# A change to a kernel

A Trainium2 kernel in raw Bass. Each change is traced through the code before it is run; then its result is given, and at the end why.

## The inputs

From the reference program:

~~~python
kernel_name = 'mk_flamingo_gated_d1_seqx_r2_793fd1'
~~~

The reference program's inputs, by name, type and shape:

~~~text
x: float32 [4, 1024, 1024]
ctx_1024: float32 [4, 1024, 512]
g_xattn: float32 [1]
g_ffn: float32 [1]
L0_xattn_in_proj_w: float32 [1024, 512]
L0_xattn_conv_w: float32 [1024, 4]
L0_xattn_conv_b: float32 [1024]
L0_xattn_x_proj_w: float32 [64, 1024]
L0_xattn_dt_proj_w: float32 [1024, 32]
L0_xattn_dt_proj_b: float32 [1024]
L0_xattn_A_log: float32 [1024, 16]
L0_xattn_D: float32 [1024]
L0_ffn_gate_w: float32 [32, 1024]
L0_ffn_gate_bias: float32 [32]
L0_ffn_w1: float32 [32, 1024, 512]
L0_ffn_w2: float32 [32, 512, 1024]
L0_ffn_w3: float32 [32, 1024, 512]
L0_ffn_shared_gate: float32 [1024, 1024]
L0_ffn_shared_up: float32 [1024, 1024]
L0_ffn_shared_down: float32 [1024, 1024]
~~~

## The kernel

This version passes the check below. Parts that the changes do not touch are left out, as marked.

~~~python
from contextlib import ExitStack
import concourse.bass as bass
from concourse import mybir
P = 128
B, L, DM = 4, 1024, 512
DI, NST, DR, DC = 1024, 16, 32, 4
H, F, FS = 1024, 512, 1024
NE, TOPK, NG, TG = 32, 4, 4, 2
CAP = 2 * (2 * 512 * TOPK // NE)
NT = B * L
SCALE, EPS = 2.0, 1e-5
ET = DI // P
KD = DM // P
KH = H // P
# ... lines 15 to 17 left out
HB = 512
# ... lines 19 to 23 left out
TB = 32
NC = L // TB
GN = 4
NH = NST // 2
BAND = 8
ROW = NC * NH
SKEW = 2 * BAND * ROW + ROW
# ... lines 31 to 37 left out
def after(eng, sem, value):
    if isinstance(value, int):
        if value > 0:
            eng.wait_ge(sem, value)
    else:
        assert value.min_val > 0
        eng.wait_ge(sem, value)
# ... lines 45 to 61 left out
class Steps:
    def __init__(self, eng, sem, per):
        self.eng, self.sem, self.per, self.n, self.turn = eng, sem, per, 0, 0
# ... lines 65 to 70 left out
    def then(self, ins, gate=None):
# ... lines 72 to 74 left out
        if gate is not None:
            self.eng.sem_inc(gate, 1)
def inverse_root(st, dve, y, var, tmp):
    st.then(dve.tensor_scalar(tmp[:, 0:1], var, EPS, None, ALU.add))
    st.then(dve.tensor_scalar(tmp[:, 1:2].bitcast(I32), tmp[:, 0:1].bitcast(I32), 1, None, ALU.arith_shift_right))
    st.then(dve.tensor_scalar(y.bitcast(I32), tmp[:, 1:2].bitcast(I32), -1.0, float(0x5F3759DF), ALU.mult, ALU.add))
    for _ in range(NEWTON):
        st.then(dve.scalar_tensor_tensor(out=tmp[:, 1:2], in0=y, scalar=y, in1=tmp[:, 0:1], op0=ALU.mult, op1=ALU.mult))
        st.then(dve.tensor_scalar(tmp[:, 1:2], tmp[:, 1:2], -0.5, 1.5, ALU.mult, ALU.add))
        st.then(dve.tensor_tensor(y, y, tmp[:, 1:2], ALU.mult))
def inverse_roots(st, dve, y, var, tmp):
    st.then(dve.tensor_scalar(tmp[:, 0, :], var, EPS, None, ALU.add))
    st.then(dve.tensor_scalar(tmp[:, 1, :].bitcast(I32), tmp[:, 0, :].bitcast(I32), 1, None, ALU.arith_shift_right))
    st.then(dve.tensor_scalar(y.bitcast(I32), tmp[:, 1, :].bitcast(I32), -1.0, float(0x5F3759DF), ALU.mult, ALU.add))
    for _ in range(NEWTON):
        st.then(dve.tensor_tensor(tmp[:, 1, :], y, y, ALU.mult))
        st.then(dve.tensor_tensor(tmp[:, 1, :], tmp[:, 1, :], tmp[:, 0, :], ALU.mult))
        st.then(dve.tensor_scalar(tmp[:, 1, :], tmp[:, 1, :], -0.5, 1.5, ALU.mult, ALU.add))
        st.then(dve.tensor_tensor(y, y, tmp[:, 1, :], ALU.mult))
def mamba_inputs(nc, io, dr):
# ... lines 95 to 102 stand in the diff
        conv_w = sb("conv_w", [P, ET, DC])
        conv_b = sb("conv_b", [P, ET])
        dt_b = sb("dt_b", [P, ET])
        a_neg = sb("a_neg", [P, ET, NST + 1])
        ident = sb("ident1", [P, P])
        ctxT = sb("ctxT", [P, 2, KD, L])
        u = sb("u", [P, 2, ET, L])
        xd = sb("xd", [DR + 2 * NST, L])
        xds = sb("xd_split", [P, L], F32R)
        ebuf = sb("ebuf", [P, SR, L])
        rbuf = sb("rbuf", [P, SR, L])
# ... lines 114 to 127 stand in the diff
        psV = ctx.enter_context(nc.psum_tensor("psV", [P, L], F32))
        psW = ctx.enter_context(nc.psum_tensor("psD", [P, L], F32))
        psD = psW[0:DR + 2 * NST]
        vT = psV[:].rearrange("p (t c) -> p t c", c=P)
# ... lines 132 to 138 stand in the diff
        s_u = sem("p1_u_ready")
        s_xp = sem("p1_xproj_done")
        s_xd = sem("p1_xd_ready")
        s_xdhi = sem("p1_xd_heads")
# ... lines 143 to 149 stand in the diff
        s_exp = sem("p1_exp_done")
        s_ln = sem("p1_ln_done")
        s_cs = sem("p1_correction_steps")
        s_cor = sem("p1_correction")
        s_lc = sem("p1_log1p")
        s_dl = sem("p1_delta")
        s_du = sem("p1_du")
        s_dutr = sem("p1_du_transposed")
        s_duhi = sem("p1_du_heads")
        s_dulo = sem("p1_du_rests")
# ... lines 160 to 177 stand in the diff
        s_btz = sem("p1_b_bands_zero")
        s_zero = sem("p1_zero")
        s_a = sem("p1_a")
# ... lines 181 to 184 left out
        def steps(body):
            for s in range(Q + DUT + 1):
                body(s)
# ... lines 188 to 195 stand in the diff
            return u[:, (q // ET) % 2, q % ET, start:start + size]
        def times_u(eng, q):
# ... lines 198 to 211 stand in the diff
            ctx_src = io["ctxT"].rearrange("b (k p) l -> b p k l", p=P)
            sp.dma_start(w_in[:, :, 0:HB], w_src[:, :, 0:HB]).then_inc(s_first, 16)
            sp.dma_start(ctxT[:, 0, :, 0:HB], ctx_src[0][:, :, 0:HB]).then_inc(s_first, 16)
            for dst, src in ((w_x[:], io["w_x"].rearrange("(t p) k -> p t k", p=P)),
                             *((w_dt[k * DR:(k + 1) * DR], io["w_dt"]) for k in range(P // DR)),
                             (conv_w[:], io["conv_w"].rearrange("(t p) k -> p t k", p=P)),
# ... lines 218 to 287 stand in the diff
            sp.wait_ge(s_ast, 16)
            sp.wait_ge(s_cst, 16 * B)
            sp.wait_ge(s_btst, 4 * P // TB * 16 * B)
            for s in s_ust:
# ... lines 292 to 308 stand in the diff
                    after(pe, s_conv, q - 1)
                for k in range(KD):
                    mm = pe.matmul(psX[q % 2][:, hb * HB:(hb + 1) * HB], w_in[:, k, et * P:(et + 1) * P],
                                   ctxT[:, b % 2, k, hb * HB:(hb + 1) * HB], start=(k == 0), stop=(k == KD - 1))
                if hb:
                    mm.then_inc(s_psx, 1)
            def dt_proj(q):
                et = q % ET
                if et == 0:
                    pe.wait_ge(s_xdhi, 2 * (q // ET + 1))
# ... lines 319 to 335 stand in the diff
                pe.wait_ge(s_u, q + 1)
                if q % ET == 0:
                    after(pe, s_xd, q // ET)
                    after(pe, s_xdlo, 2 * (q // ET))
                for hb in range(2):
# ... lines 341 to 388 stand in the diff
        @block.scalar
        def _(act):
            act.wait_ge(s_w, 16 * 10)
            act.activation(w_dts[:], w_dt, ACT.Copy).then_inc(s_wdhi, 1)
            act.activation(a_neg[:, :, 0:NST], a_neg[:, :, 0:NST], ACT.Exp).then_inc(s_a, 1)
            def low_rank(b):
# ... lines 395 to 397 left out
                after(act, s_dt, b * ET)
                for k in range(2):
                    act.activation(xds[k * DR:(k + 1) * DR, :], psD[0:DR, :], ACT.Copy).then_inc(s_xdhi, 1)
# ... lines 401 to 421 stand in the diff
                after(act, s_dulo, q)
                act.activation(duT[:, 0], du_bank(q), ACT.Copy).then_inc(s_duhi, 1)
            def softplus(q):
                et = q % ET
# ... lines 426 to 436 stand in the diff
                    act.wait_ge(s_abs, q + 1)
                    for e in (q - 1, q):
                        act.activation(ebuf[:, e % SR, :], ebuf[:, e % SR, :], ACT.Exp, scale=-1.0).then_inc(s_exp, 1)
            def log_pair(q):
                if q % 2:
                    act.wait_ge(s_exp, q + 1)
                    after(act, s_dl, q - SR + 1)
# ... lines 444 to 460 stand in the diff
        @block.vector
        def _(dve):
            dve.memset(zero[:], 0.0).then_inc(s_zero, 1)
# ... lines 464 to 486 stand in the diff
                dve.wait_ge(s_psx, q + 1)
                after(dve, s_ust[q % (2 * ET)], (q // (2 * ET)) * 16)
                after(dve, s_du, q - 2 * ET + 1)
                cv.start(q)
                cv.then(dve.tensor_scalar(u_at(q), px[:, :], conv_w[:, et, DC - 1:DC], conv_b[:, et:et + 1],
                                          ALU.mult, ALU.add))
                for k in range(1, DC):
                    ins = dve.scalar_tensor_tensor(out=u_at(q, k, L - k), in0=px[:, 0:L - k],
                                                   scalar=conv_w[:, et, DC - 1 - k:DC - k], in1=u_at(q, k, L - k),
                                                   op0=ALU.mult, op1=ALU.add)
                    if k < DC - 1:
                        cv.then(ins)
                    else:
                        ins.then_inc(s_conv, 1)
                cv.end()
            def correction(q):
# ... lines 503 to 506 left out
                cs.then(dve.tensor_scalar(cbuf[:], ebuf[:, q % SR, :], 1.0, 1.0, ALU.add, ALU.subtract))
                dve.tensor_tensor(ebuf[:, q % SR, :], ebuf[:, q % SR, :], cbuf[:], ALU.subtract).then_inc(s_cor, 1)
            def du_rest(q):
# ... lines 510 to 520 stand in the diff
                    dve.tensor_tensor(xds[(2 + k) * DR:(3 + k) * DR, :], psD[0:DR, :], f32(xds[0:DR, :]),
                                      ALU.subtract).then_inc(s_xdlo, 1)
# ... lines 523 to 535 stand in the diff
                    dve.wait_ge(s_w, 16 * 10)
                    dve.wait_ge(s_wdhi, 1)
# ... lines 538 to 553 stand in the diff
            def delta(q):
                e = q % SR
# ... lines 556 to 565 stand in the diff
    with ExitStack() as ctx:
        sb = lambda name, shape, dt=F32: ctx.enter_context(nc.sbuf_tensor(name, shape, dt))
        sem = Semaphores(nc, ctx)
        NU = B * ET
        SETS = NU * NST
        PARTS = 4
        CP = NC // PARTS
        HR = 4
        AHEAD, BEHIND = 3, 6
        GATED, SKIPPED = 1, 6
        ident = sb("ident2", [P, P])
        skip = sb("skip", [P, P])
        gate = sb("gate2", [P, 1])
        m = sb("m", [P, 2, TB, NC, NH], F32R)
        duT = sb("du_taps", [P, NC, P], F32R)
        c = sb("c", [P, NST, L])
        ad = sb("ad", [P, 2, NST + 1])
        dl = sb("dl", [P, 2, L])
        dbu = sb("dbu", [P, 2, GN, L])
        h = sb("h", [P, HR, L])
        aux = sb("aux", [P, ET, P])
        da = [ctx.enter_context(nc.psum_tensor(f"da{i}", [P, L], F32)) for i in range(2)]
        psb = ctx.enter_context(nc.psum_tensor("psb", [P, CP, TB, GN], F32))
        psy = ctx.enter_context(nc.psum_tensor("psy", [P, ET, P], F32))
# ... lines 590 to 595 left out
        s_cl = [sem(f"p2_c_loaded{n}") for n in range(NST)]
# ... lines 597 to 611 left out
        def units(body):
            for i in range(NU):
                for n in range(NST):
                    body(i, n, i * NST + n)
        @block.sync
        def _(sp):
# ... lines 618 to 621 left out
            def load_du(i, r):
                after(sp, s_mm, (i - 1) * NST + NST - PARTS + r + 1 if i else 0)
                for part in range(2):
                    for twin in range(2):
                        sp.dma_start(f32(duT[part * 2 * TB + twin:(part + 1) * 2 * TB:2, r * CP:(r + 1) * CP, :]),
                                     dr["duT"][i, twin][:, r * CP:(r + 1) * CP, :]).then_inc(s_du[r], 16)
            def load_m(b, half):
                if b:
                    sp.wait_ge(s_mm, (b * ET - 1) * NST + (half + 1) * NH)
                else:
                    sp.wait_ge(s_zero, 2)
                for part in range(2):
                    for a in range(TB // BAND):
                        band = dr["bT"][b, part, half]
# ... lines 636 to 645 left out
            def load_silu(i):
                sp.wait_ge(s_skip, i + 1)
                sp.dma_start(aux[:], dr["szT"][i]).then_inc(s_szl, 16)
# ... lines 649 to 693 left out
        def _(act):
            act.dma_start(gate[:], io["g_x"].partition_broadcast(P)).then_inc(s_c, 16)
            act.dma_start(ident[:], io["ident"]).then_inc(s_c, 16)
            act.wait_ge(s_c, 32)
            act.activation(gate[:], gate[:], ACT.Tanh).then_inc(s_gate, 1)
            def copy_input(k):
# ... lines 700 to 704 left out
                act.activation(dbu[:, g % 2].rearrange("p n (t c) -> p n t c", c=NC)[:, :, :, r * CP:(r + 1) * CP],
                               psb[:].rearrange("p c t n -> p n t c"), ACT.Copy).then_inc(s_ev, 1)
            def unit(i, n, k):
# ... lines 708 to 710 left out
                act.activation(da[k % 2][:, :], dl[:, i % 2, :], ACT.Exp, scale=ad[:, i % 2, n:n + 1]).then_inc(s_da, 1)
                copy_input(k + AHEAD)
                if n == 2:
                    after(act, s_skip, i)
                    act.activation(skip[:], ident[:], ACT.Copy, scale=ad[:, i % 2, NST:NST + 1]).then_inc(s_sk, 1)
# ... lines 716 to 719 left out
        def _(dve):
            dve.memset(f32(m[:, 0]), 0.0).then_inc(s_zero, 1)
            def gate_tile(i):
                dve.wait_ge(s_szl, i * 16 + 16)
                dve.wait_ge(s_ys, i * NST + NST)
                dve.scalar_tensor_tensor(out=aux[:], in0=psy[:], scalar=gate[:, 0:1], in1=aux[:],
                                         op0=ALU.mult, op1=ALU.mult).then_inc(s_gated, 1)
            def unit(i, n, k):
# ... lines 728 to 730 left out
                dve.tensor_tensor_scan(h[:, k % HR, :], da[k % 2][:, :], dbu[:, (k // GN) % 2, k % GN, :], 0.0, ALU.mult,
                                       ALU.add).then_inc(s_scan, 1)
# ... lines 733 to 747 left out
        def _(pe):
            pe.wait_ge(s_c, 32)
            def multiply_b(k):
# ... lines 751 to 753 left out
                if k % (ET * NST) in (0, NH):
                    pe.wait_ge(s_m[k % (ET * NST) // NH], (i // ET + 1) * 2 * TB // BAND * 16)
                after(pe, s_ev, k)
                for j in range(CP):
                    mm = pe.matmul(psb[:, j], duT[:, r * CP + j, :], m[:, g // 2, :, r * CP + j, g % 2 * GN:(g % 2 + 1) * GN], start=True, stop=True)
                mm.then_inc(s_mm, 1)
            def add_state(k):
# ... lines 761 to 764 left out
                for t in range(ET):
                    mm = pe.matmul(psy[:, t, :], h[:, k % HR, t * P:(t + 1) * P], ident[:], is_transpose=True,
                                   start=(n == 0 and t % 4 == 0), stop=(n == NST - 1 and t % 4 == 3))
                mm.then_inc(s_ys, 1)
# ... lines 769 to 771 left out
                if 0 <= n - SKIPPED < ET // 2:
                    for t in (2 * (n - SKIPPED), 2 * (n - SKIPPED) + 1):
                        mm = pe.matmul(psy[:, t, :], ut[:, t * P:(t + 1) * P], skip[:], start=False, stop=False)
                    if n == SKIPPED + ET // 2 - 1:
                        mm.then_inc(s_skip, 1)
# ... lines 777 to 781 left out
def shared_pass(nc, io, dr, part, slots, weights, out=None):
    route = part == 0
    with ExitStack() as ctx:
        nm = lambda name: f"{name}_s{part}"
        sb = lambda name, shape, dt=F32: ctx.enter_context(nc.sbuf_tensor(nm(name), shape, dt))
        ps = lambda name, shape: ctx.enter_context(nc.psum_tensor(nm(name), shape, F32))
        named = Semaphores(nc, ctx)
        sem = lambda name: named(nm(name))
# ... lines 790 to 794 left out
        ident = sb("ident", [P, P])
# ... lines 796 to 802 left out
        if route:
            psX = ps("psXT", [P, 2, 4, P])
# ... lines 805 to 811 left out
            bias = sb("bias", [P, NE])
# ... lines 813 to 818 left out
            stats, mv, root, rstd = sb("stats", [P, 12]), sb("mv", [P, 2]), sb("root", [P, 2]), sb("rstd", [P, 1])
# ... lines 820 to 944 left out
        if route:
            @block.gpsimd
            def _(pool):
# ... lines 948 to 951 left out
                def add_x(j, par):
                    pool.wait_ge(s_x[par], j * 32 + 32)
                    pool.tensor_tensor(xt[:, par, :], xt[:, par, :], xin[:, par, :], ALU.add).then_inc(s_add, 1)
# ... lines 955 to 958 left out
                def pair(j):
                    for par in range(2):
# ... lines 961 to 963 left out
                        if not (isinstance(j, int) and j == 0):
                            pool.wait_ge(s_sct[par], j * 16 * TOPK)
                            pool.tensor_tensor(tok[:, par:par + 1], tok[:, par:par + 1], step[:], ALU.add).then_inc(s_tok, 1)
# ... lines 967 to 976 left out
        else:
            @block.gpsimd
            def _(pool):
# ... lines 980 to 982 left out
                def pair(j):
                    for par in range(2):
                        t = j * 2 + par
                        after(pool, s_sum, (t - 2) * SUMS + TOPK if not isinstance(t, int) or t >= 2 else 0)
                        pool.tensor_copy(si[:, par, :], slots[:, bass.ds(t * TOPK, TOPK)]).then_inc(s_si, 1)
# ... lines 988 to 995 left out
        def _(pe):
# ... lines 997 to 999 left out
            def x_transpose(t, par):
                pe.wait_ge(s_xn, t + 1)
                after(pe, s_xlo, 2 * t)
                for k in range(KH):
                    mm = pe.transpose(psX[:, k // 4, k % 4, :], xn[:, par, k * P:(k + 1) * P], ident[:])
                mm.then_inc(s_xtr, 1)
            def product(dst, lhs, rhs, done):
                for n, (l, r) in enumerate(zip(lhs, rhs)):
                    pe.matmul(dst, l[0], r[0], start=(n == 0), stop=False)
                    pe.matmul(dst, l[0], r[1], start=False, stop=False)
                    mm = pe.matmul(dst, l[1], r[0], start=False, stop=(n == len(lhs) - 1))
                if done is not None:
                    mm.then_inc(done, 1)
# ... lines 1013 to 1022 left out
            def pair(j):
                for par in range(2):
# ... lines 1025 to 1033 left out
                    if route:
                        after(pe, s_posr, t)
                        for k in range(KH):
                            mm = pe.matmul(psR[:, 0:NE], xTf[:, par, k, :], gw[:, k, :], start=(k == 0), stop=(k == KH - 1))
                        mm.then_inc(s_lg, 1)
# ... lines 1039 to 1056 left out
            def h_transpose(t):
                pe.wait_ge(s_h, t + 1)
                after(pe, s_hlo, t)
                for k in range(KF):
                    mm = pe.transpose(psH[:, k, :], sg[:, k * P:(k + 1) * P], ident[:])
                mm.then_inc(s_htr, 1)
# ... lines 1063 to 1068 left out
        def _(act):
            act.wait_ge(s_c, 16 * NCONST)
            act.activation(gate[:], gate[:], ACT.Tanh).then_inc(s_tanh, 1)
            def x_head(t, par, j):
# ... lines 1073 to 1075 left out
                for hb in range(2):
                    ks = slice(4 * hb, 4 * hb + 4)
                    act.activation(xT[:, par, 0, ks, :], psX[:, hb], ACT.Copy).then_inc(s_xhi, 1)
                    act.activation(xTf[:, par, ks, :], psX[:, hb], ACT.Copy).then_inc(s_xhi, 1)
            def pair(j):
                for par in range(2):
# ... lines 1082 to 1084 left out
                    if route:
# ... lines 1086 to 1088 left out
                        act.activation(th[:], psR[:, 0:NE], ACT.Tanh, scale=0.5).then_inc(s_th, 1)
# ... lines 1090 to 1093 left out
                    act.activation(sg[:], psG[:], ACT.Silu).then_inc(s_sg, 1)
                    if route and not last:
                        x_head(t + 1, 1 - par, j + par)
            def h_head(t):
                act.wait_ge(s_htr, t + 1)
                after(act, s_d, t)
                act.activation(hT[:, 0], psH[:], ACT.Copy).then_inc(s_hhi, 1)
            def scaled_out(t, j, par):
                act.wait_ge(s_d, t + 1)
                after(act, s_acst[par], j * 16)
                act.activation(ac[:, par, :], psO[:], ACT.Copy, scale=gate[:, 0:1]).then_inc(s_ac, 1)
            if route:
                x_head(0, 0, 0)
            for m in range(3):
                for half in range(2):
                    act.wait_ge(s_raw[m % 2][half], 16 * (m // 2 + 1))
                    act.activation(wsp[:, m, 0, halves[half]], raw[:, m % 2, halves[half]], ACT.Copy).then_inc(s_whi, 1)
# ... lines 1111 to 1252 left out
def experts(nc, io, dr):
    with ExitStack() as ctx:
        sb = lambda name, shape, dt=F32: ctx.enter_context(nc.sbuf_tensor(name, shape, dt))
        ps = lambda name, shape: ctx.enter_context(nc.psum_tensor(name, shape, F32))
        sem = Semaphores(nc, ctx)
# ... lines 1258 to 1262 left out
        ident = sb("ident4", [P, P])
# ... lines 1264 to 1367 left out
        def _(pe):
            pe.wait_ge(s_c, 16)
            def transpose_round(kind, t, hb, n, bank, e):
# ... lines 1371 to 1376 left out
                for k in range(4):
                    mm = pe.transpose(psT[bank][:, k, :], src[:, k * P:(k + 1) * P], ident[:])
                mm.then_inc(s_tr, 1)
            def product(dst, lhs, rhs, done, ks, ready=None):
                for k in ks:
# ... lines 1382 to 1386 left out
                    mm = pe.matmul(dst, l[1], r[0], start=False, stop=(k == len(lhs) - 1))
# ... lines 1388 to 1530 left out
    dr = {k: dt("scratch_" + k, s) for k, s in dict(
        a=(ET, P, NST + 1), x1=(TT, P, H), gated=(B, L, H), u=(B * ET, P, L), dl=(B * ET, P, L), szT=(B * ET, P, ET, P),
        c=(B, NST, L), xn=(NT, H), acc=(TT, P, H), ob=(NE * CAP, H)).items()}
# ... lines 1534 to 1543 left out
def kernel(x, ctx_1024, g_xattn, g_ffn, L0_xattn_in_proj_w, L0_xattn_conv_w, L0_xattn_conv_b, L0_xattn_x_proj_w,
# ... lines 1545 to 1551 left out
    arrays = dict(
# ... lines 1553 to 1556 left out
        ident=np.eye(P, dtype=np.float32), tri=np.triu(np.ones((P, P), np.float32), 1),
# ... lines 1558 to 1562 left out
    io = {k: nc.dram_tensor("in_" + k, a.shape, mybir.dt.from_np(a.dtype), kind="ExternalInput").ap()
# ... lines 1564 to 1568 left out
~~~

## The check

Each version is built for the chip and then run in the instruction-level simulator with its race detector on. The run must end, and the outputs must be finite and agree with the reference within bounds. A version can fail by a data race, a semaphore race, a deadlock, NaN or inf, wrong values, a read of memory that it has not written, or a refusal by the build. The simulator fills memory that was never written with NaN and refuses most reads of bytes that still belong to an earlier tile.

## Change 1, to the kernel above

~~~diff
--- before.py
+++ after.py
@@ -95,8 +95,17 @@
     with ExitStack() as ctx:
         sb = lambda name, shape, dt=F32: ctx.enter_context(nc.sbuf_tensor(name, shape, dt))
         sem = Semaphores(nc, ctx)
-        Q, SR, ZG = B * ET, 4, 4
-        USILU, XP, ZS, SZT, DT, LOG, DUT = 1, 2, ZG, ZG + 1, ET + 2, ET + 4, ET + 6
+        Q, SR, ZG, ZR = B * ET, 4, 2, 4
+        USILU, XP, DT, LOG, DUT = 1, 1, ET + 1, ET + 3, ET + 5
+        def z_steps(g):
+            if g < ET:
+                a = 1 + 3 * (g // 2) + g % 2
+                return (a, a), (a + 1, a + 1)
+            a = 13 + (g - ET) * 5 // 2
+            return (a, a + 1), (a + 2, a + 3)
+        counted = {ZG * g + i: (z_steps(g)[0][i], z_steps(g)[1][i]) for g in range(Q // ZG) for i in range(ZG)}
+        z_counted = [[k for k in range(Q) if counted[k][0] == s] for s in range(Q + DUT + 1)]
+        z_gated = [[k for k in range(Q) if counted[k][1] == s] for s in range(Q + DUT + 1)]
         w_in = sb("w_in", [P, KD, DI])
         w_x = sb("w_x", [P, ET, DR + 2 * NST])
         w_dts = sb("w_dt_split", [P, DI], F32R)
@@ -114,14 +123,13 @@
         lbuf = sb("lbuf", [P, SR, L])
         cbuf = sb("cbuf", [P, L])
         w_dt = cbuf[:, 0:DI]
-        xs = sb("xs", [P, L])
-        xz = sb("xz", [P, 2, L])
-        szT = sb("szT", [P, ET, P])
+        xz = sb("xz", [P, ZR, L])
         duT = sb("duT", [P, 2, ET, P], F32R)
         bT = sb("bT", [P, 2, 2, ET, NH], F32R)
+        bF = sb("bF", [P, ET, NST])
         zero = sb("zero1", [P, ROW])
         stats = sb("stats", [P, 12])
-        mv = sb("mv", [P, ZG, 2])
+        mv = sb("mv", [P, 2, ZG, 2])
         rstd = sb("rstd", [P, 2, 2, ZG])
         root = sb("root", [P, 2, ZG])
         psX = [ctx.enter_context(nc.psum_tensor(f"psX{i}", [P, L], F32)) for i in range(2)]
@@ -132,7 +140,7 @@
         s_w = sem("p1_weights")
         s_first = sem("p1_first_operands")
         s_w2 = sem("p1_in_proj_rest")
-        s_ctx = sem("p1_ctx_loaded")
+        s_ctx = [sem(f"p1_ctx_loaded{i}") for i in range(2)]
         s_psx = sem("p1_in_projected")
         s_cv = sem("p1_conv_steps")
         s_conv = sem("p1_conv_done")
@@ -143,7 +151,6 @@
         s_xdlo = sem("p1_xd_rests")
         s_wdhi = sem("p1_dt_weight_heads")
         s_wdlo = sem("p1_dt_weight_rests")
-        s_relu = sem("p1_relu_done")
         s_cst = sem("p1_c_stored")
         s_dt = sem("p1_step_sizes")
         s_abs = sem("p1_abs_done")
@@ -160,18 +167,18 @@
         s_dust = [sem(f"p1_du_stored{i}") for i in range(2)]
         s_st = [sem(f"p1_delta_stored{i}") for i in range(SR)]
         s_ust = [sem(f"p1_u_stored{i}") for i in range(2 * ET)]
-        s_xs = sem("p1_x_loaded_for_stats")
         s_bn = sem("p1_bn_stats")
         s_fence = sem("p1_dve_gate")
         s_mv = sem("p1_mean_and_variance")
         s_rt = sem("p1_root_steps")
         s_z = sem("p1_z_scales")
-        s_xz = [sem(f"p1_xz_loaded{i}") for i in range(2)]
+        s_xz = [sem(f"p1_x_loaded{i}") for i in range(ZR)]
         s_sz = sem("p1_gate")
         s_sztr = sem("p1_gate_transposed")
         s_szev = sem("p1_gate_copied")
-        s_szst = sem("p1_gate_stored")
+        s_szst = [sem(f"p1_gate_stored{i}") for i in range(ZR)]
         s_bttr = sem("p1_b_transposed")
+        s_bf = sem("p1_b_copied")
         s_bthi = sem("p1_b_heads")
         s_btlo = sem("p1_b_rests")
         s_btst = sem("p1_b_stored")
@@ -188,8 +195,6 @@
         def on_tile(s, lag, do):
             if 0 <= s - lag < Q:
                 do(s - lag)
-        def passed(s, lag):
-            return min(max(s - lag + 1, 0), Q)
         def batch_at(s, et):
             return s // ET - 1 if s % ET == et and 0 < s // ET <= B else None
         def u_at(q, start=0, size=L):
@@ -198,14 +203,10 @@
             eng.wait_ge(s_dl, q + 1)
             eng.tensor_tensor(ebuf[:, q % SR, :], rbuf[:, q % SR, :], u_at(q), ALU.mult).then_inc(s_du, 1)
         tail = lambda q: q >= Q - LOG
-        late = lambda q: q >= Q - ET
+        drain = lambda s: s >= Q
         def du_bank(q):
-            bank = psX[q % 2] if q + DUT >= Q else psV
+            bank = psX[q % 2] if drain(q + DUT) else psV
             return bank[:].rearrange("p (t c) -> p t c", c=P)
-        def dt_bank(q):
-            return psW if late(q) and q % 2 else psV
-        def b_before(s):
-            return min(max((s - 4) // ET, 0), B)
         @block.sync
         def _(sp):
             w_src = io["w_in"].rearrange("(k p) e -> p k e", p=P)
@@ -218,70 +219,70 @@
                              (conv_b[:], io["conv_b"]), (dt_b[:], io["dt_b"]),
                              (a_neg[:], io["a_log_d"].rearrange("(t p) k -> p t k", p=P)), (ident[:], io["ident"])):
                 sp.dma_start(dst, src).then_inc(s_w, 16)
-            sp.dma_start(ctxT[:, 0, :, HB:L], ctx_src[0][:, :, HB:L]).then_inc(s_ctx, 16)
+            sp.dma_start(ctxT[:, 0, :, HB:L], ctx_src[0][:, :, HB:L]).then_inc(s_ctx[0], 16)
             sp.dma_start(w_in[:, :, HB:DI], w_src[:, :, HB:DI]).then_inc(s_w2, 16)
             def x_tile(q):
                 return io["x"][q // ET, (q % ET) * P:(q % ET + 1) * P, :]
-            def load_stats(q):
-                after(sp, s_bn, q)
-                sp.dma_start(xs[:], x_tile(q)).then_inc(s_xs, 16)
-            def load_z(q):
-                after(sp, s_sztr, q - 1)
-                sp.dma_start(xz[:, q % 2, :], x_tile(q)).then_inc(s_xz[q % 2], 16)
+            def load_x(k):
+                after(sp, s_szst[k % ZR], (k // ZR) * 16)
+                sp.dma_start(xz[:, k % ZR, :], x_tile(k)).then_inc(s_xz[k % ZR], 16)
             def load_ctx(b):
                 after(sp, s_psx, (b - 1) * ET)
-                sp.dma_start(ctxT[:, b % 2], ctx_src[b]).then_inc(s_ctx, 16)
+                sp.dma_start(ctxT[:, b % 2], ctx_src[b]).then_inc(s_ctx[b % 2], 16)
             def store_u(q):
                 sp.wait_ge(s_u, q + 1)
                 sp.dma_start(dr["u"][q], u_at(q)).then_inc(s_ust[q % (2 * ET)], 16)
             def store_c(b):
                 sp.wait_ge(s_xd, b + 1)
                 sp.dma_start(dr["c"][b], xd[DR + NST:DR + 2 * NST, :]).then_inc(s_cst, 16)
-            def store_b(b):
-                sp.wait_ge(s_bthi, b + 1)
-                sp.wait_ge(s_btlo, b + 1)
-                if b == 0:
-                    sp.wait_ge(s_btz, 16)
-                for part in range(2):
-                    for twin in range(2):
-                        for k in range(P // TB):
-                            band = dr["bT"][b, part]
-                            diagonal = bass.AP(band.tensor, band.offset + twin * BAND * ROW + k * ET * NH,
-                                               [[SKEW, TB], [TB * SKEW, 2], [1, ET * NH]])
-                            sp.dma_start(diagonal, f32(bT[k::P // TB, part]).rearrange("t h j n -> t h (j n)"))\
-                                .then_inc(s_btst, 16)
+            def store_b(b, part, twin):
+                if part == 0 and twin == 0:
+                    sp.wait_ge(s_bthi, b + 1)
+                    sp.wait_ge(s_btlo, b + 1)
+                    sp.wait_ge(s_btz, 16 * (b + 1))
+                for k in range(P // TB):
+                    band = dr["bT"][b, part]
+                    diagonal = bass.AP(band.tensor, band.offset + twin * BAND * ROW + k * ET * NH,
+                                       [[SKEW, TB], [TB * SKEW, 2], [1, ET * NH]])
+                    sp.dma_start(diagonal, f32(bT[k::P // TB, part]).rearrange("t h j n -> t h (j n)")).then_inc(s_btst, 16)
             def store_delta(q):
                 sp.wait_ge(s_dl, q + 1)
                 sp.dma_start(dr["dl"][q], rbuf[:, q % SR, :]).then_inc(s_st[q % SR], 16)
-            def store_gate(q):
-                sp.wait_ge(s_szev, q + 1)
-                sp.dma_start(dr["szT"][q], szT[:]).then_inc(s_szst, 16)
+            def store_gate(k):
+                sp.wait_ge(s_szev, k + 1)
+                sp.dma_start(dr["szT"][k].rearrange("p t c -> p (t c)"), xz[:, k % ZR, :]).then_inc(s_szst[k % ZR], 16)
             def store_du(q):
                 for part, ready in ((0, s_duhi), (1, s_dulo)):
                     sp.wait_ge(ready, q + 1)
                     sp.dma_start(dr["duT"][q, part].rearrange("t (k j) e -> (t k) j e", j=ET), f32(duT[:, part]))\
                         .then_inc(s_dust[part], 16)
-            def clear_b():
+            def clear_b(b):
                 sp.wait_ge(s_zero, 1)
-                bands = dr["bT"].rearrange("b c h z -> (b c h z)").rearrange("(p r z) -> p r z", p=P, z=ROW)
+                bands = dr["bT"][b].rearrange("c h z -> (c h z)").rearrange("(p r z) -> p r z", p=P, z=ROW)
                 sp.dma_start(bands, zero[:].unsqueeze(1).to_broadcast([P, bands.shape[1], ROW])).then_inc(s_btz, 16)
             def step(s):
-                on_tile(s, 0, load_stats)
-                if s == 3:
-                    clear_b()
-                on_tile(s, DUT, store_du)
+                on_tile(s, LOG + 1, store_delta)
+                for g in range(2, Q // ZG):
+                    if z_steps(g)[0][0] - 1 == s:
+                        for i in range(ZG):
+                            load_x(ZG * g + i)
                 if s % ET == 1 and s // ET + 1 < B:
                     load_ctx(s // ET + 1)
+                if s % ET == 3 and s // ET < B:
+                    clear_b(s // ET)
+                on_tile(s, DUT, store_du)
                 on_tile(s, XP, store_u)
-                on_tile(s, LOG + 1, store_delta)
-                b = batch_at(s, 3)
+                b = batch_at(s, 2)
                 if b is not None:
                     store_c(b)
-                b = batch_at(s, 4)
-                if b is not None:
-                    store_b(b)
-                on_tile(s, ZS - 1, load_z)
-                on_tile(s, SZT, store_gate)
+                for i in range(4):
+                    b = batch_at(s, 4 + i)
+                    if b is not None:
+                        store_b(b, i // 2, i % 2)
+                for k in z_gated[s]:
+                    store_gate(k)
+            for k in range(2 * ZG):
+                load_x(k)
             steps(step)
             sp.wait_ge(s_a2, 1)
             sp.dma_start(dr["a"].rearrange("t p n -> p t n"), a_neg[:]).then_inc(s_ast, 16)
@@ -292,17 +293,24 @@
                 sp.wait_ge(s, 16 * B // 2)
             for s in s_st:
                 sp.wait_ge(s, 16 * Q // SR)
-            for s in (*s_dust, s_szst):
+            for s in s_dust:
                 sp.wait_ge(s, 16 * Q)
+            for s in s_szst:
+                sp.wait_ge(s, 16 * Q // ZR)
         @block.tensor
         def _(pe):
             pe.wait_ge(s_first, 32)
+            readers = []
+            def take_v(*then):
+                for sem_, n in readers:
+                    pe.wait_ge(sem_, n)
+                readers[:] = then
             def in_proj(q, hb):
                 b, et = q // ET, q % ET
                 if et == 0 and hb == 0 and b:
-                    pe.wait_ge(s_ctx, b * 16 + 16)
+                    pe.wait_ge(s_ctx[b % 2], (b // 2) * 16 + 16)
                 if q == 0 and hb == 1:
-                    pe.wait_ge(s_ctx, 16)
+                    pe.wait_ge(s_ctx[0], 16)
                 if q == HB // P and hb == 0:
                     pe.wait_ge(s_w2, 16)
                 if hb == 0:
@@ -319,17 +327,9 @@
                     pe.wait_ge(s_xdlo, 2 * (q // ET + 1))
                 if q == 0:
                     pe.wait_ge(s_wdlo, 2)
-                if dt_bank(q) is psV:
-                    after(pe, s_duhi, min(passed(q + DT, DUT), Q - DUT))
-                    after(pe, s_dulo, min(passed(q + DT, DUT), Q - DUT))
-                    after(pe, s_szev, passed(q + DT - 1, SZT))
-                    after(pe, s_bthi, b_before(q + DT))
-                    after(pe, s_btlo, b_before(q + DT))
-                else:
-                    pe.wait_ge(s_xd, B)
-                after(pe, s_abs, q - 1 if late(q) and q > Q - ET else q)
+                take_v((s_abs, q + 1))
                 for hb in range(2):
-                    mm = pe.matmul(dt_bank(q)[:, hb * HB:(hb + 1) * HB], w_dts[:, et * P:(et + 1) * P],
+                    mm = pe.matmul(psV[:, hb * HB:(hb + 1) * HB], w_dts[:, et * P:(et + 1) * P],
                                    xds[:, hb * HB:(hb + 1) * HB], start=True, stop=True)
                 mm.then_inc(s_dt, 1)
             def x_proj(q):
@@ -341,48 +341,50 @@
                     mm = pe.matmul(psD[:, hb * HB:(hb + 1) * HB], w_x[:, q % ET, :], u_at(q, hb * HB, HB),
                                    start=(q % ET == 0), stop=(q % ET == ET - 1))
                 mm.then_inc(s_xp, 1)
-            def gate_transpose(q):
-                pe.wait_ge(s_sz, q + 1)
-                after(pe, s_szev, q)
-                after(pe, s_abs, passed(q + SZT, DT))
-                after(pe, s_relu, passed(q + SZT, DT) - (Q - ET))
-                after(pe, s_bthi, b_before(q + SZT))
-                after(pe, s_btlo, b_before(q + SZT))
+            def gate_transpose(k):
+                pe.wait_ge(s_sz, k + 1)
+                take_v((s_szev, k + 1))
                 for t in range(ET):
-                    mm = pe.transpose(vT[:, t, :], xz[:, q % 2, t * P:(t + 1) * P], ident[:])
+                    mm = pe.transpose(vT[:, t, :], xz[:, k % ZR, t * P:(t + 1) * P], ident[:])
                 mm.then_inc(s_sztr, 1)
             def b_transpose(b):
                 pe.wait_ge(s_xd, b + 1)
-                after(pe, s_szev, passed((b + 1) * ET + 3, SZT))
-                after(pe, s_abs, passed((b + 1) * ET + 3, DT))
-                after(pe, s_relu, passed((b + 1) * ET + 3, DT) - (Q - ET))
+                take_v((s_bf, b + 1))
                 for t in range(ET):
                     mm = pe.transpose(vT[:, t, 0:NST], xd[DR:DR + NST, t::ET], ident[DR:DR + NST, DR:DR + NST])
                 mm.then_inc(s_bttr, 1)
             def du_transpose(q):
                 pe.wait_ge(s_du, q + 1)
-                if q + DUT < Q:
-                    after(pe, s_szev, passed(q + DUT - 1, SZT))
-                    after(pe, s_abs, passed(q + DUT - 1, DT))
-                    after(pe, s_bthi, b_before(q + DUT))
-                    after(pe, s_btlo, b_before(q + DUT))
+                if not drain(q + DUT):
+                    take_v((s_dulo, q + 1))
                 else:
-                    pe.wait_ge(s_conv, Q)
-                    pe.wait_ge(s_duhi, q - 1)
-                    pe.wait_ge(s_dulo, q - 1)
+                    pe.wait_ge(s_conv, Q - 1 + q % 2)
+                    if drain(q + DUT - 2):
+                        pe.wait_ge(s_dulo, q - 1)
                 for t in range(ET):
                     mm = pe.transpose(du_bank(q)[:, t, :], ebuf[:, q % SR, t::ET], ident[:])
                 mm.then_inc(s_dutr, 1)
             def step(s):
                 if s == 1:
                     pe.wait_ge(s_w, 16 * 10)
-                on_tile(s, DUT, du_transpose)
-                on_tile(s, 0, lambda q: in_proj(q, 0))
-                on_tile(s, DT, dt_proj)
-                on_tile(s, 0, lambda q: in_proj(q, 1))
-                on_tile(s, SZT, gate_transpose)
+                if drain(s):
+                    on_tile(s, DT, dt_proj)
+                    on_tile(s, DUT, du_transpose)
+                else:
+                    on_tile(s, DUT, du_transpose)
+                    on_tile(s, 0, lambda q: in_proj(q, 0))
+                    on_tile(s, DT, dt_proj)
+                    if s < DT:
+                        for k in z_gated[s][:1]:
+                            gate_transpose(k)
+                    on_tile(s, 0, lambda q: in_proj(q, 1))
+                if s >= DT:
+                    for k in z_gated[s][:1]:
+                        gate_transpose(k)
                 on_tile(s, XP, x_proj)
-                b = batch_at(s, 3)
+                for k in z_gated[s][1:]:
+                    gate_transpose(k)
+                b = batch_at(s, 2)
                 if b is not None:
                     b_transpose(b)
             steps(step)
@@ -401,21 +403,22 @@
                 act.activation(xd[:, :], psD, ACT.Copy).then_inc(s_xd, 1)
             def b_head(b):
                 act.wait_ge(s_bttr, b + 1)
+                after(act, s_btlo, b)
+                act.activation(bF[:], vT[:, :, 0:NST], ACT.Copy).then_inc(s_bf, 1)
+                act.wait_ge(s_bf, b + 1)
                 after(act, s_btst, b * 4 * P // TB * 16)
-                act.activation(bT[:, 0], vT[:, :, 0:NST].rearrange("p j (h n) -> p h j n", n=NH), ACT.Copy).then_inc(s_bthi, 1)
+                act.activation(bT[:, 0], bF[:].rearrange("p j (h n) -> p h j n", n=NH), ACT.Copy).then_inc(s_bthi, 1)
             def u_silu(q):
                 act.wait_ge(s_conv, q + 1)
                 act.activation(u_at(q), u_at(q), ACT.Silu).then_inc(s_u, 1)
-            def z_silu(q):
-                et, par = q % ZG, (q // ZG) % 2
-                act.wait_ge(s_z, q // ZG + 1)
-                act.wait_ge(s_xz[q % 2], (q // 2) * 16 + 16)
-                act.activation(xz[:, q % 2, :], xz[:, q % 2, :], ACT.Silu, bias=rstd[:, par, 1, et:et + 1],
-                               scale=rstd[:, par, 0, et:et + 1]).then_inc(s_sz, 1)
-            def gate_copy(q):
-                act.wait_ge(s_sztr, q + 1)
-                after(act, s_szst, q * 16)
-                act.activation(szT[:], vT, ACT.Copy).then_inc(s_szev, 1)
+            def z_silu(k):
+                i, par = k % ZG, (k // ZG) % 2
+                act.wait_ge(s_z, k // ZG + 1)
+                act.activation(xz[:, k % ZR, :], xz[:, k % ZR, :], ACT.Silu, bias=rstd[:, par, 1, i:i + 1],
+                               scale=rstd[:, par, 0, i:i + 1]).then_inc(s_sz, 1)
+            def gate_copy(k):
+                act.wait_ge(s_sztr, k + 1)
+                act.activation(xz[:, k % ZR, :], psV[:, :], ACT.Copy).then_inc(s_szev, 1)
             def du_head(q):
                 act.wait_ge(s_dutr, q + 1)
                 after(act, s_dust[0], q * 16)
@@ -426,11 +429,8 @@
                 act.wait_ge(s_dt, q + 1)
                 after(act, s_st[q % SR], (q // SR) * 16)
                 after(act, s_dutr, q - SR + 1)
-                if not late(q):
-                    act.activation(rbuf[:, q % SR, :], psV[:, :], ACT.Relu, bias=dt_b[:, et:et + 1])
-                else:
-                    act.wait_ge(s_relu, q + 1 - (Q - ET))
-                act.activation(ebuf[:, q % SR, :], dt_bank(q)[:, :], ACT.Abs, bias=dt_b[:, et:et + 1]).then_inc(s_abs, 1)
+                act.activation(rbuf[:, q % SR, :], psV[:, :], ACT.Relu, bias=dt_b[:, et:et + 1])
+                act.activation(ebuf[:, q % SR, :], psV[:, :], ACT.Abs, bias=dt_b[:, et:et + 1]).then_inc(s_abs, 1)
             def exp_pair(q):
                 if q % 2:
                     act.preload_act_table_set("natural_log_exp_and_others")
@@ -444,17 +444,32 @@
                     for e in (q - 1, q):
                         act.activation(lbuf[:, e % SR, :], ebuf[:, e % SR, :], ACT.Ln, bias=1.0).then_inc(s_ln, 1)
             def step(s):
-                on_tile(s, DUT, du_head)
-                on_tile(s, DT + 1, log_pair)
-                on_tile(s, USILU, u_silu)
-                on_tile(s, ZS, z_silu)
-                b = batch_at(s, 2)
+                b = batch_at(s, 1)
                 if b is not None:
                     low_rank(b)
-                on_tile(s, DT, softplus)
+                if drain(s):
+                    on_tile(s, DT + 1, log_pair)
+                    on_tile(s, USILU, u_silu)
+                    on_tile(s, DT, softplus)
+                    on_tile(s, DUT, du_head)
+                else:
+                    on_tile(s, DUT, du_head)
+                    on_tile(s, DT + 1, log_pair)
+                    if s < DT:
+                        for k in z_gated[s]:
+                            z_silu(k)
+                        for k in z_gated[s][:1]:
+                            gate_copy(k)
+                    on_tile(s, USILU, u_silu)
+                if s >= DT:
+                    for k in z_gated[s]:
+                        z_silu(k)
+                if not drain(s):
+                    on_tile(s, DT, softplus)
                 on_tile(s, DT, exp_pair)
-                on_tile(s, SZT, gate_copy)
-                b = batch_at(s, 3)
+                for k in z_gated[s][0 if s >= DT else 1:]:
+                    gate_copy(k)
+                b = batch_at(s, 2)
                 if b is not None:
                     b_head(b)
             steps(step)
@@ -464,23 +479,23 @@
             cv = Steps(dve, s_cv, DC - 1)
             cs = Steps(dve, s_cs, 1)
             rt = Steps(dve, s_rt, 3 + 4 * NEWTON)
-            def gate_stats(q):
-                dve.wait_ge(s_xs, q * 16 + 16)
-                after(dve, s_mv, q)
-                dve.bn_stats(stats[:, 0:6], xs[:, 0:HB])
-                dve.bn_stats(stats[:, 6:12], xs[:, HB:L]).then_inc(s_bn, 1)
-                dve.wait_ge(s_bn, q + 1)
+            def gate_stats(k):
+                i, par = k % ZG, (k // ZG) % 2
+                dve.wait_ge(s_xz[k % ZR], (k // ZR) * 16 + 16)
+                after(dve, s_mv, k)
+                dve.bn_stats(stats[:, 0:6], xz[:, k % ZR, 0:HB])
+                dve.bn_stats(stats[:, 6:12], xz[:, k % ZR, HB:L]).then_inc(s_bn, 1)
+                dve.wait_ge(s_bn, k + 1)
                 dve.sem_inc(s_fence, 1)
-                if q % ZG == 0:
-                    after(dve, s_z, q // ZG)
-                dve.bn_aggr(mv[:, q % ZG, :], stats[:, :]).then_inc(s_mv, 1)
+                after(dve, s_z, k // ZG - 1)
+                dve.bn_aggr(mv[:, par, i, :], stats[:, :]).then_inc(s_mv, 1)
             def gate_scales(g):
                 rt.start(g)
                 dve.wait_ge(s_mv, g * ZG + ZG)
                 after(dve, s_sz, (g - 1) * ZG)
-                inverse_roots(rt, dve, rstd[:, g % 2, 0, :], mv[:, :, 1], root)
+                inverse_roots(rt, dve, rstd[:, g % 2, 0, :], mv[:, g % 2, :, 1], root)
                 rt.end()
-                dve.scalar_tensor_tensor(out=rstd[:, g % 2, 1, :], in0=mv[:, :, 0], scalar=-1.0,
+                dve.scalar_tensor_tensor(out=rstd[:, g % 2, 1, :], in0=mv[:, g % 2, :, 0], scalar=-1.0,
                                          in1=rstd[:, g % 2, 0, :], op0=ALU.mult, op1=ALU.mult).then_inc(s_z, 1)
             def convolve(q):
                 et, px = q % ET, psX[q % 2]
@@ -510,11 +525,11 @@
                 dve.wait_ge(s_duhi, q + 1)
                 after(dve, s_dust[1], q * 16)
                 dve.tensor_tensor(duT[:, 1], du_bank(q), f32(duT[:, 0]), ALU.subtract).then_inc(s_dulo, 1)
-            def relu(q):
-                dve.wait_ge(s_dt, q + 1)
-                after(dve, s_st[q % SR], (q // SR) * 16)
-                dve.tensor_scalar(rbuf[:, q % SR, :], dt_bank(q)[:, :], dt_b[:, q % ET:q % ET + 1], 0.0, ALU.add,
-                                  ALU.max).then_inc(s_relu, 1)
+            def delta_sum(q):
+                e = q % SR
+                dve.wait_ge(s_lc, q + 1)
+                dve.tensor_tensor(rbuf[:, e, :], rbuf[:, e, :], lbuf[:, e, :], ALU.add).then_inc(s_dl, 1)
+                times_u(dve, q)
             def xd_rest(b):
                 dve.wait_ge(s_xd, b + 1)
                 for k in range(2):
@@ -523,13 +538,11 @@
             def b_rest(b):
                 dve.wait_ge(s_bthi, b + 1)
                 after(dve, s_btst, b * 4 * P // TB * 16)
-                dve.tensor_tensor(bT[:, 1], vT[:, :, 0:NST].rearrange("p j (h n) -> p h j n", n=NH), f32(bT[:, 0]),
+                dve.tensor_tensor(bT[:, 1], bF[:].rearrange("p j (h n) -> p h j n", n=NH), f32(bT[:, 0]),
                                   ALU.subtract).then_inc(s_btlo, 1)
             def step(s):
-                on_tile(s, DUT, du_rest)
-                on_tile(s, 0, gate_stats)
-                if s % ZG == ZG - 1 and s < Q:
-                    gate_scales(s // ZG)
+                if not drain(s):
+                    on_tile(s, DUT, du_rest)
                 if s == 0:
                     dve.wait_ge(s_a, 1)
                     dve.tensor_scalar(a_neg[:, :, 0:NST], a_neg[:, :, 0:NST], -1.0, None, ALU.mult).then_inc(s_a2, 1)
@@ -538,16 +551,22 @@
                     for k in (1, 3):
                         dve.tensor_tensor(w_dts[k * DR:(k + 1) * DR], w_dt[k * DR:(k + 1) * DR],
                                           f32(w_dts[k * DR:(k + 1) * DR]), ALU.subtract).then_inc(s_wdlo, 1)
-                b = batch_at(s, 2)
+                b = batch_at(s, 1)
                 if b is not None:
                     xd_rest(b)
-                on_tile(s, DT, lambda q: relu(q) if late(q) else None)
-                on_tile(s, LOG, correction)
-                on_tile(s, LOG + 1, lambda q: times_u(dve, q) if tail(q) else None)
-                on_tile(s, 0, convolve)
                 b = batch_at(s, 3)
                 if b is not None:
                     b_rest(b)
+                if drain(s):
+                    on_tile(s, LOG + 1, lambda q: delta_sum(q) if tail(q) else None)
+                on_tile(s, LOG, correction)
+                if drain(s):
+                    on_tile(s, DUT, du_rest)
+                for k in z_counted[s]:
+                    gate_stats(k)
+                    if k % ZG == ZG - 1:
+                        gate_scales(k // ZG)
+                on_tile(s, 0, convolve)
             steps(step)
         @block.gpsimd
         def _(pool):
@@ -556,10 +575,9 @@
                 pool.wait_ge(s_ln, q + 1)
                 pool.wait_ge(s_cor, q + 1)
                 pool.tensor_tensor(lbuf[:, e, :], lbuf[:, e, :], ebuf[:, e, :], ALU.add).then_inc(s_lc, 1)
-                pool.wait_ge(s_lc, q + 1)
-                after(pool, s_relu, q + 1 - (Q - ET))
-                pool.tensor_tensor(rbuf[:, e, :], rbuf[:, e, :], lbuf[:, e, :], ALU.add).then_inc(s_dl, 1)
                 if not tail(q):
+                    pool.wait_ge(s_lc, q + 1)
+                    pool.tensor_tensor(rbuf[:, e, :], rbuf[:, e, :], lbuf[:, e, :], ALU.add).then_inc(s_dl, 1)
                     times_u(pool, q)
             steps(lambda s: on_tile(s, LOG, delta))
 def selective_scan(nc, io, dr):
~~~

### Trace

1. Hunks in order.
   - Constants: ZG 4→2, ZR=4, DT=9, LOG=11, DUT=13; `z_steps` lists.
   - Buffers: xs and szT go, xz has 4 slots, bF is new, mv is doubled.
   - Semaphores: s_ctx split in 2, s_xz and s_szst in 4, s_bf new, s_relu and s_xs gone.
   - Helpers: `passed`, `late`, `dt_bank`, `b_before` go; `drain` comes.
   - SP: `load_x`, split `store_b`, `clear_b` per batch, new order.
   - PE: `take_v` guards psV; drain order.
   - ACT: bF stage, in-place gate copy, Relu always on ACT.
   - DVE: `delta_sum` for the tail, gate stats on xz.
   - Pool: the tail only makes lbuf sums.

2. Space. Bytes per partition: w_in 16384, w_x 2048, w_dts 4096, small weights 736, ident 512, ctxT 32768, u 65536, xd and xds 8192, ebuf/rbuf/lbuf 49152, cbuf 4096, xz 16384, duT 8192, bT 1024, bF 512, zero 1024, stats/mv/rstd/root 128. The sum is 210784 against about 208 KiB, so about 2000 remain. PSUM stays at psX 2×2, psV 2, psW 2 banks, which is 8.

3. Schedule. Groups 0..7 are counted at 1,2,4,5,7,8,10,11 and gated one step later, both tiles together. Groups 8..15 have a=13,15,18,20,23,25,28,30; they are counted at a, a+1 and gated at a+2, a+3. The last gates fall at 32 and 33, inside the 46 steps. Both lists are monotone in k, as the counting waits need.

4. xz slots. Could a load overwrite a tile in use? `after(sp, s_szst[k % ZR], (k // ZR) * 16)`: k=4 loads at step 3 and needs the store of k=0, issued at SP step 2. k=16 loads at 12, store of 12 was at 11. k=30 loads at 29, stores of 26, 27 were at 27, 28. Each store precedes the load on SP, so no self-block. Within a slot: stats wait s_xz; `z_silu` waits s_z, which follows bn_stats; the transpose waits s_sz; `gate_copy` waits s_sztr; the store waits s_szev. The former szT guard on s_szst is replaced by this chain.

5. Scales. mv of group g shares with g-2; `after(dve, s_z, k // ZG - 1)` asks g-1 scales, exactly through g-2. rstd shares with g-2; s_sz ≥ 2(g-1) covers its silus. Group 15 scales at 31 and needs group 13, gated at 27, 28. No later step is awaited.

6. psV. Does a writer skip a reader? Every psV use calls `take_v`, which waits for the previous user's last reader: s_abs, s_szev, s_bf or s_dulo. Relu precedes Abs on ACT's strict FIFO, as the Trainium skill's TensorE page says of ACT; du_rest waits s_duhi, so s_dulo covers du_head. After bF, b_rest no longer reads psV, so s_bf suffices.

7. Drain banks. du 19 runs at step 32 on psX[1], waiting s_conv ≥ 32; du 20 on psX[0] waits 31, through tile 30. From q=21, `drain(q + DUT - 2)` adds s_dulo ≥ q-1, so tile q-2 has left the bank. Closed.

8. Deadlock, ordinary step s=20. PE: du 7, in_proj half, dt 11 (waits s_dulo 8), second half, gate 20 (waits s_sz and s_abs 12), x_proj 19. ACT: du_head 7, log_pair if odd, u_silu 19, z_silu 20, softplus 11, exp, gate_copy. DVE: du_rest 7, correction 9, stats 22, scales not yet, convolve 20. du_rest comes before convolve, and PE's second half needs only du_rest 7 through dt 11. No cycle. At s=2, silus come first, then gate_copy 0, whose transpose precedes the second half; u_silu 1 needs conv 1 from the prior step. gate 1 follows x_proj 1 and gets szev 1 already copied.

9. Deadlock, step 32. PE: dt 23, du 19, gate 30, x_proj 31. ACT: u_silu 31, softplus 23 (waits s_dt 24 and s_dutr 20), du_head 19, z_silu 30, gate_copy 30. du 19 needs s_conv 32 and s_du 20, both earlier. DVE: correction 21, du_rest 19. At 33, `delta_sum(21)` needs s_lc 22, given by Pool at step 32 after s_cor 22. It closes.

10. Tail hand-over. s_dl and s_du come from Pool through q=20 and from DVE from 21. Is the change of incrementer ordered? DVE 21 waits s_lc 22, a later Pool instruction than both of tile 20's; each Q7 core is strict FIFO, so all eight finishing the later one means the earlier ones finished. rbuf's Relu is reached through s_ln. `times_u` waits s_dl q+1 on itself. SR reuse: log_pair q waits s_dl q-3, which delta_sum gives at step q+8, before q+10.

11. B path. bF write waits s_btlo b, so earlier rests have read it; bT writes wait s_btst 256·b, and each batch issues 4 calls × 4 DMAs × 16 = 256. The four calls fall at steps 4..7 of a batch, the head at 2 and the rest at 3. `clear_b(b)` covers 2·2·32·17·256 elements, 17 rows per partition: a whole number, if z is TB·SKEW as the diagonal implies (allocation left out).

12. s_btz. The wait `16 * (b + 1)` for b=0 stands at step 12, while clear_b(1) went out at step 11. Could increments of clear 1 fill the 16? The DMA page warns of exactly this for two DMAs in flight. Before step 11, SP has at step 9 waited s_szst for gate stores 8 and 9, issued at step 8 after clear 0 of step 3. Those stores span 128 partitions, so k=16, and the Trainium skill's DMA page states that each engine's semaphore write lands after every earlier write of that engine. The clear is also 128-partition. So clear 0 was complete before clear 1 was issued. At 19, load k=20 at step 17 waited a store from 15, after clear 11; at 27, group 14's load waits stores of 25 and 26, after clear 19.

13. s_ctx. Slot 0 carries the second half and batch 2: waits 16, then 32; load 2 waits s_psx 8. Slot 1 carries batches 1 and 3 likewise. The final waits, s_szst 16·8 and s_ust 32, match the counts. x_proj at step 1 has PE's s_w wait before it. The waits left out (correction, low_rank) are taken unchanged.

14. Weighing. The riskiest new access is `store_b` onto cleared DRAM under a shared s_btz; the gate-store wait `after(sp, s_szst[k % ZR], (k // ZR) * 16)` closes it, given the strong write order. No chain found leads to a stall or an unordered access, so the forecast is a pass, with s_btz as the residual doubt.

Verdict before the run: it passes the check (chance of passing: 78 in 100).

### Result

The version passed the check. It also gave the right result on a Trainium2 chip.

## Why change 1 passed

A near version failed with a semaphore race:

~~~text
SemaphoreRace: PE (I-582) waits for semaphore $103 p1_ctx_loaded >= 16, which can be met by SP (I-64) (incremented it to 16) and also by SP (I-70) (incremented it to 32): on hardware the wait may pass after either.
~~~

From that version to this one:

~~~diff
--- before.py
+++ after.py
@@ -97,5 +97,5 @@
         sem = Semaphores(nc, ctx)
         Q, SR, ZG, ZR = B * ET, 4, 2, 4
-        USILU, XP, DT, LOG, DUT = 1, 1, ET + 2, ET + 4, ET + 6
+        USILU, XP, DT, LOG, DUT = 1, 1, ET + 1, ET + 3, ET + 5
         def z_steps(g):
             if g < ET:
@@ -141,5 +141,5 @@
         s_first = sem("p1_first_operands")
         s_w2 = sem("p1_in_proj_rest")
-        s_ctx = sem("p1_ctx_loaded")
+        s_ctx = [sem(f"p1_ctx_loaded{i}") for i in range(2)]
         s_psx = sem("p1_in_projected")
         s_cv = sem("p1_conv_steps")
@@ -220,5 +220,5 @@
                              (a_neg[:], io["a_log_d"].rearrange("(t p) k -> p t k", p=P)), (ident[:], io["ident"])):
                 sp.dma_start(dst, src).then_inc(s_w, 16)
-            sp.dma_start(ctxT[:, 0, :, HB:L], ctx_src[0][:, :, HB:L]).then_inc(s_ctx, 16)
+            sp.dma_start(ctxT[:, 0, :, HB:L], ctx_src[0][:, :, HB:L]).then_inc(s_ctx[0], 16)
             sp.dma_start(w_in[:, :, HB:DI], w_src[:, :, HB:DI]).then_inc(s_w2, 16)
             def x_tile(q):
@@ -229,5 +229,5 @@
             def load_ctx(b):
                 after(sp, s_psx, (b - 1) * ET)
-                sp.dma_start(ctxT[:, b % 2], ctx_src[b]).then_inc(s_ctx, 16)
+                sp.dma_start(ctxT[:, b % 2], ctx_src[b]).then_inc(s_ctx[b % 2], 16)
             def store_u(q):
                 sp.wait_ge(s_u, q + 1)
@@ -309,7 +309,7 @@
                 b, et = q // ET, q % ET
                 if et == 0 and hb == 0 and b:
-                    pe.wait_ge(s_ctx, b * 16 + 16)
+                    pe.wait_ge(s_ctx[b % 2], (b // 2) * 16 + 16)
                 if q == 0 and hb == 1:
-                    pe.wait_ge(s_ctx, 16)
+                    pe.wait_ge(s_ctx[0], 16)
                 if q == HB // P and hb == 0:
                     pe.wait_ge(s_w2, 16)
~~~

The weak place is PE's first wait for the second half of context 0, `pe.wait_ge(s_ctx[0], 16)`. `load_ctx(1)` goes out at SP step 1 with no wait: `after(sp, s_psx, (b - 1) * ET)` is 0 there, the first `load_x` calls pass 0, and no SP step before it waits on anything.

With one semaphore, that load could add to the count PE waits for. The near message says so: PE's wait for `p1_ctx_loaded >= 16` can be met by I-64 or I-70, likely the `HB:L` load and `load_ctx(1)`. The Trainium skill's DMA page gives the rule: two DMAs in flight on one semaphore can reach the count before the first has landed.

Here `load_ctx(1)` increments `s_ctx[1]`. The next user of `s_ctx[0]` is batch 2, whose load waits `s_psx` ≥ 8, so PE is past the wait of 16. Batch 3 waits `s_psx` ≥ 16, so PE is past batch 1's wait.

The earlier kernel also had one semaphore. Its SP waited `s_bn` ≥ 1 in `load_stats(1)` before `load_ctx(1)`; that follows an `xs` load issued after the first context load, and by the DMA page's strongly ordered semaphore writes that likely protected it. This change removed `load_stats`.

The trace in hindsight. The forecast was right. Step 13 decided it: slot 0 waits 16 and then 32, "load 2 waits s_psx 8", and slot 1 likewise. It did not say that `load_ctx(1)` itself goes out unwaited, which is why the split is needed. Step 14 put the greatest risk on `s_btz`; step 12's chain of gate stores holds on recount, and the check accepted that order. Step 11 leaned on a left-out allocation, and step 13 took the left-out lines of `correction` and `low_rank` as unchanged.

To carry over. When a change removes a load loop that made a DMA queue wait, check for each later DMA on that queue whether it can still add to a semaphore that another engine is waiting on for an earlier DMA, ordered neither after that wait nor after the earlier DMA's increments.
